# A change to a kernel

A Trainium2 kernel in raw Bass. Each change is traced through the code before it is run; then its result is given, and at the end why.

## The kernel

This version passes the check below. Parts that the changes do not touch are left out, as marked.

~~~python
from contextlib import ExitStack
import numpy as np
import concourse.bass as bass
from concourse import mybir
ALU = mybir.AluOpType
ACT = mybir.ActivationFunctionType
AX = mybir.AxisListType
F32 = mybir.dt.float32
BF16 = mybir.dt.bfloat16
I32 = mybir.dt.int32
U32 = mybir.dt.uint32
U8 = mybir.dt.uint8
P = 128
# ... lines 14 to 19 left out
RING = 4
BANK = 512
def offsets(stages):
    at, first = 0, {}
    for name, count in stages:
        first[name] = at
        at += count
    return first, at
def decoder_layer(nc, x, ctxT, ctx_mask, norm1_w, norm2_w, in_wT, in_b, conv_w, conv_b, xp_wT, dt_wT, dt_b,
                  A_log, D_ssm, out_wT, out_b, write_wT, read_wT, decay, Wq, Wk, Wv, Wo,
                  Wg, bg, W1, b1, W2, b2, gamma, beta, out):
    B, T, D = x.shape
    DI = out_wT.shape[0]
    NS = A_log.shape[2]
    R = dt_wT.shape[0]
    TAPS = conv_w.shape[2]
    CD, M = ctxT.shape[1], ctxT.shape[2]
    HEADS = 16
    HD = D // HEADS
    E = Wg.shape[1]
    HID = W1.shape[2]
    TT = T // P
    KD = D // P
    KI = DI // P
    HALF = T // 2
    JT = HALF // P
    JS = JT - 1
# ... lines 47 to 50 left out
    VW = HD + 1
    assert HALF == BANK and M * 8 == BANK and KI * P == BANK
    EARLY = 4
# ... lines 54 to 66 left out
    def job_a(b, stage, j):
        return b * PER_A + (OFF_A[stage] + j)
    def job_d(b, stage, j):
        return b * PER_D + (SETUP_D + OFF_D[stage] + j)
    def bank_a(stage, j):
        return (OFF_A[stage] + j) % RING
    def bank_d(stage, j):
        return (OFF_D[stage] + j) % RING
    END_A, END_D = B * PER_A, SETUP_D + B * PER_D
    FEWEST = 2 * B * T // P
    TILES = FEWEST + 2 * E
    STEPS = B * T // P
    with ExitStack() as ctx:
        def sb(name, shape, dt=F32):
            return ctx.enter_context(nc.sbuf_tensor(name, shape, dt))
        def sem(name):
# ... lines 83 to 88 stand in the diff
        ident = sb("ident", [P, P])
        ones = sb("ones", [P, P])
        in_w_sb = sb("in_w_sb", [P, KD, 2 * DI])
        out_w_sb = sb("out_w_sb", [P, KI, D])
        xp_w_sb = sb("xp_w_sb", [P, KI, R + 2 * NS])
        dt_w_sb = sb("dt_w_sb", [R, DI])
# ... lines 95 to 103 left out
        d_sb = sb("d_sb", [P, KI])
        alog_sb = sb("alog_sb", [P, KI, NS])
        negA = sb("negA", [P, KI, NS])
# ... lines 107 to 114 left out
        mask_u8 = sb("mask_u8", [1, B, M], U8)
        mask_row = sb("mask_row", [1, B, M], BF16)
        mask_ones = sb("mask_ones", [1, P], BF16)
        ss = sb("ss", [P, TT])
        rt = sb("rt", [P, TT])
        rs = sb("rs", [P, TT])
# ... lines 121 to 127 stand in the diff
        arena = sb("arena", [P, WORDS])
        at = [0]
# ... lines 130 to 133 left out
        xin = carve(TT * D).rearrange("p (t d) -> p t d", d=D)
        x1 = carve(TT * D).rearrange("p (t d) -> p t d", d=D)
        base = carve(TT * D).rearrange("p (t d) -> p t d", d=D)
        g_flat = carve(2 * JT * DI)
# ... lines 138 to 143 stand in the diff
        pre = pre_flat.rearrange("p (k t) -> p k t", k=KI)
        uT = pre_flat[:, 0:TT * DI].rearrange("p (t d) -> p t d", d=DI)
        sm_flat = carve(2 * KI * T)
        xm = sm_flat[:, 0:KI * T].rearrange("p (k t) -> p k t", k=KI)
        gate = sm_flat[:, KI * T:2 * KI * T].rearrange("p (k t) -> p k t", k=KI)
        dt = carve(KI * T).rearrange("p (k t) -> p k t", k=KI)
# ... lines 150 to 159 stand in the diff
        series = dtu
        is_small = g_flat[:, T:T + KI * T // 4].bitcast(U8).rearrange("p (k t) -> p k t", k=KI)
        y = da_flat.rearrange("p (k t) -> p k t", k=KI)
        o2 = x2_out = g_flat[:, 0:TT * D].rearrange("p (t d) -> p t d", d=D)
        oT = xnT
        v_sb = g_flat[:, TT * D:2 * TT * D].rearrange("p (t d) -> p t d", d=D)
# ... lines 166 to 212 left out
        gamma_sb = sb("gamma_sb", [P, D])
        beta_sb = sb("beta_sb", [P, D])
# ... lines 215 to 222 stand in the diff
        wk_sb = gate[0:CP, 1, 0:2 * D].rearrange("p (c d) -> p c d", c=2)
        wv_sb = gate[0:CP, 2, 0:2 * D].rearrange("p (c d) -> p c d", c=2)
        w_loaded = sem("w_loaded")
        x_loaded = sem("x_loaded")
        act_full, act_drained = sem("act_full"), sem("act_drained")
        dve_full, dve_drained = sem("dve_full"), sem("dve_drained")
        consts_step = sem("consts_step")
        consts_ready = sem("consts_ready")
# ... lines 231 to 247 left out
        series_step = sem("series_step")
# ... lines 249 to 265 stand in the diff
        ln_stats = sem("ln_stats")
# ... lines 267 to 275 left out
        xs_zeroed = sem("xs_zeroed")
# ... lines 277 to 296 left out
        fin_root = sem("fin_root")
# ... lines 298 to 308 stand in the diff
            order_d += [("score", t + 2, n) for n in range(2) if t + 2 < TT]
# ... lines 310 to 329 left out
        loads = [
# ... lines 331 to 352 left out
            (bg_sb[:, :], bg.rearrange("(a n) -> a n", a=1).broadcast_to([P, E])),
            (gamma_sb[:, :], gamma.rearrange("(a n) -> a n", a=1).broadcast_to([P, D])),
            (beta_sb[:, :], beta.rearrange("(a n) -> a n", a=1).broadcast_to([P, D])),
# ... lines 356 to 362 stand in the diff
            engine.dma_start(w2_sb[:, r, :, :], W2[one].rearrange("a (k p) f -> p (a k) f", p=P)).then_inc(w_ready[r], 16)
            engine.dma_start(b1_sb[:, r, :], b1[one, :].broadcast_to([P, HID])).then_inc(w_ready[r], 16)
            engine.dma_start(b2_sb[:, r, :], b2[one, :].broadcast_to([P, D])).then_inc(w_ready[r], 16)
        def expert_tiles(engine, e):
            return (engine.value_load(bound[0:1, bass.ds(e, 1)], min_val=0, max_val=TILES - 1),
                    engine.value_load(bound[0:1, bass.ds(e + 1, 1)], min_val=2, max_val=TILES))
        @block.sync
        def _(sp):
            sp.sem_inc(x2_stored, 16)
            sp.dma_start(xin, x[0].rearrange("(t p) d -> p t d", p=P)).then_inc(x_loaded, 16)
            for dst, src in loads[0::2]:
                sp.dma_start(dst, src).then_inc(w_loaded, 16)
            def keep_x2(b):
                sp.wait_ge(ln_done, b * (2 * TT) + 2 * TT)
# ... lines 377 to 393 stand in the diff
            sp.wait_ge(ln_done, B * 2 * TT)
            sp.dma_start(x2[:, TT:NT - TT, :], x2_dram[TT:NT - TT].rearrange("t p d -> p t d")).then_inc(x2_middle, 16)
            sp.wait_ge(xs_sorted, 16 * 2 * NT)
            sp.wait_ge(routed, 1)
            sp.dma_start(tile_in, xs_dram[0:P, :]).then_inc(xs_loaded, 16)
            tiles = sp.value_load(bound[0:1, E:E + 1], min_val=FEWEST, max_val=TILES)
# ... lines 400 to 410 left out
        def _(pool):
# ... lines 412 to 427 left out
            pool.affine_select(out=headmask[:, :], in_=headmask[:, :], compare_op=ALU.is_ge, fill=0.0, base=HD - 1,
                               pattern=[[HD, 8]], channel_multiplier=-1).then_inc(consts_ready, 1)
            pool.affine_select(out=pairmask[:, 0:1], in_=pairmask[:, 0:1], compare_op=ALU.is_ge, fill=0.0,
                               base=M - 1, pattern=[[0, 1]], channel_multiplier=-1).then_inc(consts_ready, 1)
            pool.affine_select(out=pairmask[:, 1:2], in_=pairmask[:, 1:2], compare_op=ALU.is_ge, fill=0.0,
                               base=-M, pattern=[[0, 1]], channel_multiplier=1).then_inc(consts_ready, 1)
# ... lines 434 to 442 stand in the diff
                        pool.wait_ge(x_loaded, b * 16 + 16)
                        pool.wait_ge(w_loaded, LOADED)
                        pool.tensor_tensor(base[:, :, :], xin[:, :, :],
                                           out_b_sb[:, :].unsqueeze(1).broadcast_to([P, TT, D]), ALU.add)\
# ... lines 447 to 451 left out
                    blk = b * 2 + m
                    for f in range(KI):
                        if f >= 2:
                            pool.wait_ge(soft_exp, blk * KI + f + 1)
                            alone(pool)
                            pool.tensor_scalar(is_small[:, f, :], soft_e[:, f, :], SMALL_E, None, ALU.is_lt)\
                                .then_inc(small_found, 1)
                        pool.wait_ge(slope_ready, blk * KI + f + 1)
# ... lines 460 to 492 stand in the diff
                pool.wait_ge(base_ready, b * 2 + 1)
                alone(pool)
                pool.tensor_scalar(base[:, :, :], base[:, :, :], SHRINK, 1.0, ALU.mult, ALU.mult).then_inc(base_ready, 1)
            pool.wait_ge(xs_zeroed, ZEROED)
            pool.wait_ge(ln_done, B * 2 * TT)
# ... lines 498 to 507 left out
            def keep_results(e):
                first, end = expert_tiles(pool, e)
# ... lines 510 to 530 left out
        def _(act):
# ... lines 532 to 556 left out
            def mamba(b, m):
                blk = b * 2 + m
# ... lines 559 to 586 left out
                for j in range(2 * KI, 2 * KI + EARLY):
                    drain_in(f"in{m}", j, j)
                    if j == 2 * KI + 1:
# ... lines 590 to 596 stand in the diff
                    act.activation(soft_e[:, f, :], dt[:, f, :], ACT.Abs).then_inc(soft_abs, 1)
                def slope(f):
                    act.wait_ge(soft_exp, blk * KI + f + 1)
                    act.activation(series[:, f, :], soft_e[:, f, :], ACT.Copy, scale=1.0 / 3.0, bias=-0.5)\
# ... lines 601 to 614 left out
                for j in range(2):
                    act.wait_ge(act_full, job_a(b, f"bc{m}", j) + 1)
                    act.activation(bc[:, j * JT:(j + 1) * JT, :], psA[:, bank_a(f"bc{m}", j), 0:JT * 2 * NS]
# ... lines 618 to 640 stand in the diff
                        act.wait_ge(act_full, job_a(b, f"uT{m}", j) + 1)
                        act.activation(uT[:, half * JT:(half + 1) * JT, f * P:(f + 1) * P],
                                       psA[:, bank_a(f"uT{m}", j), :].rearrange("p (t c) -> p t c", t=JT), ACT.Copy)\
                           .then_inc(act_drained, 1)
                act.wait_ge(act_drained, job_a(b, f"late{m}", 2 * KI - EARLY) + RING)
# ... lines 646 to 669 stand in the diff
                for j in range(TT // 2):
                    drain(job_a(b, "v", j), bank_a("v", j), v_sb[:, 2 * j:2 * j + 2, :].rearrange("p t d -> p (t d)"))
# ... lines 672 to 712 left out
            with act.Fori(0, E // 2) as pair:
                for r in range(2):
                    first, end = expert_tiles(act, pair * 2 + r)
# ... lines 716 to 726 left out
        def _(pe):
# ... lines 728 to 731 left out
            def turn(b, stage, src, ready=None, first=0):
                for j in range(2 * KD):
# ... lines 734 to 737 left out
                    for t in range(JT):
                        mm = pe.transpose(psA[:, bank_a(stage, j), t * P:(t + 1) * P],
                                          src[:, half * JT + t, k * P:(k + 1) * P], ident[:, :])
                    mm.then_inc(act_full, 1)
            def product(out_ap, pairs):
                for i, (lhs, rhs) in enumerate(pairs):
                    mm = pe.matmul(out_ap, lhs, rhs, start=i == 0, stop=i == len(pairs) - 1)
                return mm
            def token_rows(bank, ps, t0, lhs, rhs, tiles):
                for r in range(2):
                    mm = product(ps[:, bank, r * D:(r + 1) * D],
# ... lines 749 to 757 left out
            for j in range(B // 2):
                claim_d(KD + j)
                for r in range(2):
                    mm = product(psD[:, KD + j, r * D:(r + 1) * D],
                                 [(ctx_sb[:, c, 2 * j + r, :], wv_sb[:, c, :]) for c in range(2)])
                mm.then_inc(dve_full, 1)
            def mamba(b, m):
                blk = b * 2 + m
                turn(b, f"xnT{m}", xn, normed, blk * TT)
                def project_in(stage, j, n):
# ... lines 768 to 771 left out
                    product(psA[:, bank_a(stage, j), :],
                            [(in_w_sb[:, k, f * P:(f + 1) * P], xnT[:, k, half * HALF:(half + 1) * HALF])
                             for k in range(KD)]).then_inc(act_full, 1)
                for j in range(2 * KI + EARLY):
                    project_in(f"in{m}", j, j)
                for j in range(2):
                    claim_a(job_a(b, f"rank{m}", j))
# ... lines 779 to 785 stand in the diff
                    f, half = j // 2, j % 2
                    pe.wait_ge(act_drained, job_a(b, f"rank{m}", half) + 1 + RING)
                    claim_d(job_d(b, f"z{m}", j))
                    pe.matmul(psD[:, bank_d(f"z{m}", j), :], dt_w_sb[:, f * P:(f + 1) * P],
                              rank_sb[:, half * HALF:(half + 1) * HALF], start=True, stop=True).then_inc(dve_full, 1)
# ... lines 791 to 799 stand in the diff
                for j in range(2 * KI):
                    f, half = j // 2, j % 2
                    pe.wait_ge(dtu_ready, blk * KI + f + 1)
                    claim_a(job_a(b, f"uT{m}", j))
                    for t in range(JT):
                        mm = pe.transpose(psA[:, bank_a(f"uT{m}", j), t * P:(t + 1) * P],
# ... lines 806 to 846 stand in the diff
                        for t in range(JT):
                            mm = pe.transpose(psD[:, bank_d(f"y{m}", j), t * P:(t + 1) * P],
# ... lines 849 to 860 stand in the diff
                turn(b, "oT", o2)
                pe.wait_ge(act_drained, job_a(b, "oT", 2 * KD) + RING)
                pe.wait_ge(blocks_ready, b * 3 + 1)
                for j in range(TT // 2):
                    claim_a(job_a(b, "v", j))
                    token_rows(bank_a("v", j), psA, 2 * j, oT[:, :, 1:T + 1], write_w_sb, KD).then_inc(act_full, 1)
                for j, (i, half) in enumerate(MEM_S):
                    lo, hi = max(P * i, half * HALF), (half + 1) * HALF
# ... lines 869 to 873 left out
                for j in range(2 * KD):
# ... lines 875 to 877 left out
                    for i in tiles:
                        lo, hi = max(P * i, half * HALF), (half + 1) * HALF
                        at0 = sm_first[(i, half)]
                        mm = pe.matmul(psA[:, bank_a("rT", j), lo - half * HALF:HALF], v_sb[:, i, k * P:(k + 1) * P],
# ... lines 882 to 980 left out
            def turn_tile(i):
                pe.wait_ge(xs_loaded, i * 16 + 16)
                pe.wait_ge(tileT_ready, i + 1)
                for k in range(KD):
                    mm = pe.transpose(psA[:, 0, k * P:(k + 1) * P],
# ... lines 986 to 993 left out
            def turn_hidden(i, d=0):
                for n in range(2):
                    pe.wait_ge(gelu_ready, i * 2 + (2 * d + n + 3))
                    pe.wait_ge(hidT_ready, i * 2 + (2 * d + n + 3))
                    for k in range(4):
                        mm = pe.transpose(psA[:, 1 + n, k * P:(k + 1) * P],
                                          act_hid[:, (4 * n + k) * P:(4 * n + k + 1) * P], ident[:, :])
                    mm.then_inc(turn_full, 1)
            def second_product(i, r, d=0):
                pe.wait_ge(y_ready, i + (d + 1))
                for n in range(2):
                    pe.wait_ge(hidT_ready, i * 2 + (2 * d + n + 5))
                    for k in range(4 * n, 4 * n + 4):
                        mm = pe.matmul(psD[:, 2, 0:D], hidT[:, k, :], w2_sb[:, r, k, :],
# ... lines 1008 to 1014 left out
            with pe.Fori(0, E // 2) as pair:
                for r in range(2):
                    first, end = expert_tiles(pe, pair * 2 + r)
# ... lines 1018 to 1028 left out
                    turn_hidden(end, -1)
                    second_product(end, r, -1)
# ... lines 1031 to 1039 stand in the diff
            dve.tensor_scalar(strip[:, :], iota_i, 0.0, None, ALU.max).then_inc(dve_setup, 1)
            dve.tensor_copy(expert_id[:, :], expert_i[:, :]).then_inc(expert_ready, 1)
            dve.wait_ge(w_loaded, LOADED)
            dve.tensor_scalar(lng[:, 4:5], lng[:, 0:1], -1.0, 0.0, ALU.mult, ALU.max).then_inc(dve_setup, 1)
            dve.wait_ge(act_setup, 4)
            dve.tensor_scalar(negA[:, :, :], alog_sb[:, :, :], -1.0, None, ALU.mult).then_inc(dve_setup, 1)
            dve.wait_ge(dve_setup, 3)
# ... lines 1047 to 1052 stand in the diff
                dve.wait_ge(dve_full, m + 1)
                dve.tensor_copy(kT[:, m, :, :].rearrange("p b m -> p (b m)"), psD[:, m, 0:B * M]).then_inc(dve_drained, 1)
            for j in range(B // 2):
                dve.wait_ge(dve_full, KD + j + 1)
                dve.tensor_copy(vdup[:, 2 * j:2 * j + 2, :].rearrange("p b d -> p (b d)"), psD[:, KD + j, :])\
                   .then_inc(dve_drained, 1)
            def mamba(b, m):
                blk = b * 2 + m
# ... lines 1061 to 1090 left out
                for f in range(KI):
# ... lines 1092 to 1101 left out
                    dve.wait_ge(soft_log, blk * KI + f + 1)
                    dve.wait_ge(series_step, done + 1)
                    alone(dve)
                    dve.copy_predicated(soft_ln[:, f, :], is_small[:, f, :], series[:, f, :]).then_inc(series_step, 1)
                    dve.wait_ge(series_step, done + 2)
# ... lines 1107 to 1155 stand in the diff
                    dve.wait_ge(dve_full, job_d(b, f"mo{m}", j) + 1)
                    ps = psD[:, bank_d(f"mo{m}", j), :].rearrange("p (t d) -> p t d", t=2)
                    if m == 0:
                        dve.tensor_tensor(x1[:, 2 * j:2 * j + 2, :], ps, base[:, 2 * j:2 * j + 2, :], ALU.add)\
                           .then_inc(dve_drained, 1)
# ... lines 1161 to 1168 left out
            def layer_norm(b, n, z, dst):
# ... lines 1170 to 1176 left out
                if n == 0:
                    dve.scalar_tensor_tensor(rs[:, :], aggr[:, :, 1], VAR_LIMIT / D, rs[:, :],
                                             op0=ALU.is_le, op1=ALU.mult).then_inc(inverse, 1)
                    dve.wait_ge(inverse, b * 5 + 5)
# ... lines 1181 to 1187 stand in the diff
                for j, (i, half) in enumerate(MEM_S):
                    lo, hi = max(P * i, half * HALF), (half + 1) * HALF
                    at0 = sm_first[(i, half)]
                    dve.wait_ge(dve_full, job_d(b, "mem", j) + 1)
                    dve.tensor_tensor(sm_flat[:, at0:at0 + hi - lo], psD[:, bank_d("mem", j), 0:hi - lo],
                                      strip[:, lo - P * i:hi - P * i], ALU.mult).then_inc(dve_drained, 1)
                for k in range(KD):
                    last = dve.tensor_tensor(kblk[:, k, :, :], kT[:, k, bass.ds(b, 1), :].broadcast_to([P, 8, M]),
                                             headmask[:, :].unsqueeze(2).broadcast_to([P, 8, M]), ALU.mult)
                last.then_inc(blocks_ready, 1)
                for r in range(2):
                    dve.tensor_scalar(vblk[:, :, r, 0:HD], vdup[:, bass.ds(b, 1), :].rearrange(
                        "p o (q r d) -> p (o q) r d", r=2, d=HD)[:, :, r, :], pairmask[:, r:r + 1], None, ALU.mult)
                    last = dve.tensor_copy(vblk[:, :, r, HD:VW], pairmask[:, r:r + 1].unsqueeze(1)
# ... lines 1202 to 1410 left out
~~~

## The check

Each version is built for the chip and then run in the instruction-level simulator with its race detector on. The run must end, and the outputs must be finite and agree with the reference within bounds. A version can fail by a data race, a semaphore race, a deadlock, NaN or inf, wrong values, a read of memory that it has not written, or a refusal by the build. The simulator fills memory that was never written with NaN and refuses most reads of bytes that still belong to an earlier tile. The race detector takes semaphore waits and drains, with what follows from them, as order. Queue order serves between TensorE's matmuls and transposes, except in the row-tile case below; on another engine it does not order a compute instruction's write after an earlier compute instruction's read, whatever the distance. It also counts as data races, when nothing orders them, two engines on one PSUM bank and 32-partition quadrant, reads included; two matmuls from different row tiles of one tiling mode into one bank and quadrant; and two Pool instructions in which different Q7 cores both read or both write the same 16 partitions, the cores being counted from each operand's start partition. A wait on an engine's compute instruction covers its earlier compute instructions. Most reads of SBUF or PSUM bytes last written under another tensor's name are refused, padding included.

## Change 1, to the kernel above

~~~diff
--- before.py
+++ after.py
@@ -83,6 +83,7 @@
             return ctx.enter_context(nc.semaphore(name))
         psA = ctx.enter_context(nc.psum_tensor("psA", [P, RING, BANK], F32))
         psD = ctx.enter_context(nc.psum_tensor("psD", [P, RING, BANK], F32))
+        c_dram = nc.dram_tensor("c_dram", (2 * B * NS, T), F32, kind="Internal").ap()
         x2_dram = nc.dram_tensor("x2_dram", (NT - TT, P, D), F32, kind="Internal").ap()
         xs_dram = nc.dram_tensor("xs_dram", ((TILES + 1) * P, D), F32, kind="Internal").ap()
         ys_dram = nc.dram_tensor("ys_dram", (TILES * P, D), F32, kind="Internal").ap()
@@ -121,7 +122,8 @@
         stats = sb("stats", [P, TT, 6])
         aggr = sb("aggr", [P, TT, 2])
         bc = sb("bc", [P, TT, 2 * NS])
-        bcol = sb("bcol", [P, 2, JT])
+        carry = sb("carry", [P, NS, KI])
+        diag_d = sb("diag_d", [P, KI, P])
         mx = sb("mx", [P, 2, 8])
         rsum = sb("rsum", [P, 2, HEADS])
         WORDS = 41100
@@ -138,6 +140,7 @@
         g = g_flat.rearrange("p (u j d) -> p u j d", u=2, j=JT)
         xn = g_flat[:, 0:TT * D].rearrange("p (t d) -> p t d", d=D)
         rank_sb = g_flat[0:R, 0:T]
+        xd_sb = g_flat[0:R + 2 * NS, 0:T]
         xnT_flat = carve(KD * (T + 1))
         xnT = xnT_flat.rearrange("p (k t) -> p k t", k=KD)
         pre_flat = carve(KI * (T + TAPS - 1))
@@ -150,10 +153,11 @@
         yT_flat = carve(TT * DI)
         yT = yT_flat.rearrange("p (t d) -> p t d", d=DI)
         h_flat = carve(2 * KI * HALF)
-        h = h_flat.rearrange("p (u k t) -> p u k t", u=2, k=KI)
+        h_ring = h_flat.rearrange("p (r t) -> p r t", t=HALF)
         dtu = h_flat.rearrange("p (k t) -> p k t", k=KI)
         da_flat = carve(2 * KI * HALF)
-        da = da_flat.rearrange("p (u k t) -> p u k t", u=2, k=KI)
+        da_ring = da_flat.rearrange("p (r t) -> p r t", t=HALF)
+        c_rows = xnT_flat[:, 0:4 * HALF].rearrange("p (r t) -> p r t", t=HALF)
         squares_out = da_flat[:, 0:TT * D].rearrange("p (t d) -> p t d", d=D)
         soft_e = da_flat.rearrange("p (k t) -> p k t", k=KI)
         soft_ln = yT_flat.rearrange("p (k t) -> p k t", k=KI)
@@ -215,8 +219,7 @@
         fstats = sb("fstats", [P, 2, TT, 6])
         faggr = sb("faggr", [P, 2, TT, 2])
         frt = sb("frt", [P, 2, 2, TT])
-        zeros = sb("zeros", [P, 4 * D])
-        weighed_h = zeros[:, :].rearrange("p (u d) -> p u d", u=2)
+        zeros = sb("zeros", [P, 2 * D])
         acc = picked[:, 0]
         iota_i = base[:, 0:T // D, :].rearrange("p t d -> p (t d)").bitcast(I32)
         ctx_sb = gate[0:CP, 0, 0:2 * B * 2 * M].rearrange("p (c b m) -> p c b m", c=2, b=B)
@@ -249,17 +252,18 @@
         gate_ready = sem("gate_ready")
         dt_ready = sem("dt_ready")
         dtu_ready = sem("dtu_ready")
-        y_zero = sem("y_zero")
-        bcol_ready = sem("bcol_ready")
-        g_ready = sem("g_ready")
+        b_by_act = sem("b_by_act")
+        b_by_pool = sem("b_by_pool")
         da_ready = sem("da_ready")
         dbu_full = sem("dbu_full")
         scanned = sem("scanned")
-        hT_full = sem("hT_full")
+        c_stored = sem("c_stored")
+        c_loaded = sem("c_loaded")
+        carried = sem("carried")
+        c_weighed = sem("c_weighed")
         summed = sem("summed")
-        c_weighed = sem("c_weighed")
-        c_added = sem("c_added")
-        gated = sem("gated")
+        y_kept = sem("y_kept")
+        diag_ready = sem("diag_ready")
         xb_ready = sem("xb_ready")
         sum01 = sem("sum01")
         base_ready = sem("base_ready")
@@ -298,11 +302,17 @@
         stored = sem("stored")
         waits_passed = sem("waits_passed")
         CONSTS = 10
-        UNITS = 2 * NS
+        CHUNKS = NS * KI
+        RUN = 2 * CHUNKS
+        DA_SLOTS = H_SLOTS = 8
+        C_SLOTS = 4
+        FILL_AHEAD, SUM_AFTER, DECAY_AHEAD, WEIGH_AFTER = 2, 6, 4, 4
         def alone(engine):
             engine.sem_inc(waits_passed, 1)
-        def unit(b, m, s, half):
-            return b * (2 * UNITS) + s * 2 + (m * UNITS + half)
+        def chunk(r):
+            half, c = divmod(r, CHUNKS)
+            n, f = divmod(c, KI)
+            return half, n, f
         order_d = [("score", 0, 0), ("score", 0, 1), ("score", 1, 0), ("score", 1, 1)]
         order_a = []
         for t in range(TT + 2):
@@ -356,7 +366,7 @@
         ] + [(ctx_sb[:, :, b, r * M:(r + 1) * M], ctxT[b].rearrange("(c p) m -> p c m", p=CP))
              for b in range(B) for r in range(2)]
         LOADED = 16 * len(loads)
-        ZEROED = 16 * (-(-(TILES + 1) // 4) + (TILES - FEWEST) // 4)
+        ZEROED = 16 * (-(-(TILES + 1) // 2) + (TILES - FEWEST) // 2)
         def load_expert(engine, e, r):
             one = bass.ds(e, 1)
             engine.dma_start(w1_sb[:, r, :, :], W1[one].rearrange("a (k p) f -> p (a k) f", p=P)).then_inc(w_ready[r], 16)
@@ -377,17 +387,32 @@
                 sp.dma_start(x2_dram[bass.ds(b * TT, TT)].rearrange("t p d -> p t d"), x2_out).then_inc(x2_stored, 16)
             sp.wait_ge(consts_ready, 1)
             rows = xs_dram.rearrange("(p r) d -> p (r d)", p=P)
-            for c in range(-(-(TILES + 1) // 4)):
-                lo, hi = c * 4 * D, min((c + 1) * 4 * D, (TILES + 1) * D)
+            for c in range(-(-(TILES + 1) // 2)):
+                lo, hi = c * 2 * D, min((c + 1) * 2 * D, (TILES + 1) * D)
                 sp.dma_start(rows[:, lo:hi], zeros[:, 0:hi - lo]).then_inc(xs_zeroed, 16)
             rows = ys_dram[FEWEST * P:TILES * P, :].rearrange("(p r) d -> p (r d)", p=P)
-            for c in range((TILES - FEWEST) // 4):
-                sp.dma_start(rows[:, c * 4 * D:(c + 1) * 4 * D], zeros[:, :]).then_inc(xs_zeroed, 16)
-            with sp.Fori(0, B - 1) as b:
-                sp.wait_ge(sum01, b + 1)
-                sp.dma_start(xin, x[bass.ds(b + 1, 1)].rearrange("a (t p) d -> p (a t) d", p=P))\
-                  .then_inc(x_loaded, 16)
-                keep_x2(b)
+            for c in range((TILES - FEWEST) // 2):
+                sp.dma_start(rows[:, c * 2 * D:(c + 1) * 2 * D], zeros[:, :]).then_inc(xs_zeroed, 16)
+            def broadcast_c(b, m):
+                blk = b * 2 + m
+                sp.wait_ge(act_drained, job_a(b, f"rank{m}", 1) + 1 + RING)
+                sp.dma_start(c_dram[blk * NS:(blk + 1) * NS, :], xd_sb[R + NS:R + 2 * NS, :]).then_inc(c_stored, 16)
+                sp.wait_ge(act_full, job_a(b, f"late{m}", 2 * KI - EARLY))
+                sp.wait_ge(c_stored, 16 * (blk + 1))
+                for v in range(2 * NS):
+                    half, n = divmod(v, NS)
+                    if v >= C_SLOTS:
+                        sp.wait_ge(c_weighed, blk * RUN + (v - C_SLOTS + 1) * KI)
+                    sp.dma_start(c_rows[:, v % C_SLOTS, :],
+                                 c_dram[blk * NS + n:blk * NS + n + 1, half * HALF:(half + 1) * HALF]
+                                 .broadcast_to([P, HALF])).then_inc(c_loaded, 16)
+            for b in range(B):
+                broadcast_c(b, 0)
+                broadcast_c(b, 1)
+                if b < B - 1:
+                    sp.wait_ge(sum01, b + 1)
+                    sp.dma_start(xin, x[b + 1].rearrange("(t p) d -> p t d", p=P)).then_inc(x_loaded, 16)
+                    keep_x2(b)
             sp.wait_ge(x2_stored, 16 * B)
             sp.wait_ge(sum01, B)
             sp.dma_start(x2[:, 0:TT, :], x2_dram[0:TT].rearrange("t p d -> p t d")).then_inc(x2_first, 16)
@@ -434,9 +459,7 @@
             pool.wait_ge(act_setup, 5)
             pool.affine_select(out=strip[:, :], in_=strip[:, :], compare_op=ALU.is_ge, fill=0.0, base=-1,
                                pattern=[[1, T]], channel_multiplier=-1).then_inc(consts_ready, 1)
-            pool.sem_inc(g_ready, JT + 1)
-            pool.sem_inc(c_added, 2)
-            with pool.Fori(0, B) as b:
+            for b in range(B):
                 for m in range(2):
                     if m == 0:
                         pool.wait_ge(x2_stored, b * 16 + 16)
@@ -460,33 +483,36 @@
                         alone(pool)
                         pool.tensor_tensor(series[:, f, :], series[:, f, :], soft_e[:, f, :], ALU.mult)\
                             .then_inc(cubic_step, 1)
-                    pool.wait_ge(y_zero, blk + 1)
+                    def spread_b(v):
+                        half, n = divmod(v, NS)
+                        t = half * JT + JS
+                        if v >= 2:
+                            pool.wait_ge(dbu_full, blk * RUN + (v - 1) * KI)
+                        pool.tensor_scalar(g[:, v % 2, JS, :], uT[:, t, :], bc[:, t, n:n + 1],
+                                           1.0, ALU.mult, ALU.mult).then_inc(b_by_pool, 1)
+                    def weigh_c(r):
+                        half, n, f = chunk(r)
+                        if f == 0:
+                            pool.wait_ge(c_loaded, 16 * (blk * 2 * NS + half * NS + n + 1))
+                            if half == 0:
+                                pool.wait_ge(scanned, blk * RUN + r + KI)
+                                first = r % H_SLOTS
+                                pool.tensor_copy(carry[:, n, :].unsqueeze(2),
+                                                 h_ring[:, first:first + KI, HALF - 1:HALF]).then_inc(carried, 1)
+                                pool.wait_ge(carried, blk * NS + n + 1)
+                        pool.wait_ge(scanned, blk * RUN + r + 1)
+                        pool.tensor_tensor(h_ring[:, r % H_SLOTS, :], h_ring[:, r % H_SLOTS, :],
+                                           c_rows[:, (half * NS + n) % C_SLOTS, :], ALU.mult).then_inc(c_weighed, 1)
+                    pool.wait_ge(act_drained, job_a(b, f"uT{m}", 2 * KI) + RING)
+                    pool.wait_ge(c_stored, 16 * (blk + 1))
                     alone(pool)
-                    def scale_b(s, half):
-                        u = unit(b, m, s, half)
-                        pool.wait_ge(bcol_ready, u + 1)
-                        pool.wait_ge(dbu_full, u * KI + 1)
-                        alone(pool)
-                        for j in range(JT):
-                            pool.tensor_scalar(g[:, half, j, :], uT[:, half * JT + j, :], bcol[:, half, j:j + 1],
-                                               1.0, ALU.mult, ALU.mult).then_inc(g_ready, 1)
-                    def add_last(s, half):
-                        u = unit(b, m, s, half)
-                        t = half * JT + JS
-                        pool.wait_ge(c_weighed, u + 2)
-                        pool.wait_ge(c_added, u + 1)
-                        alone(pool)
-                        pool.tensor_tensor(yT[:, t, :], yT[:, t, :], weighed_h[:, half, :], ALU.add)\
-                            .then_inc(c_added, 1)
-                    for half in range(2):
-                        pool.wait_ge(act_drained, job_a(b, f"uT{m}", 2 * KI - 1 + half) + RING)
-                        scale_b(0, half)
-                    with pool.Fori(0, NS - 1) as s:
-                        for half in range(2):
-                            scale_b(s + 1, half)
-                            add_last(s, half)
-                    for half in range(2):
-                        add_last(NS - 1, half)
+                    spread_b(0)
+                    spread_b(1)
+                    for r in range(RUN + WEIGH_AFTER):
+                        if r % KI == KI - 2 and r // KI + 1 >= 2 and r // KI + 1 < 2 * NS:
+                            spread_b(r // KI + 1)
+                        if r >= WEIGH_AFTER:
+                            weigh_c(r - WEIGH_AFTER)
                 pool.wait_ge(dve_drained, job_d(b, "mo1", TT // 2) + RING)
                 pool.wait_ge(sum01, b + 1)
                 pool.tensor_tensor(base[:, :, :], base[:, :, :], o2[:, :, :], ALU.add).then_inc(base_ready, 1)
@@ -590,7 +616,7 @@
                         silu_conv(KI - 1)
                 for j in range(2):
                     act.wait_ge(act_full, job_a(b, f"rank{m}", j) + 1)
-                    act.activation(rank_sb[:, j * HALF:(j + 1) * HALF], psA[0:R, bank_a(f"rank{m}", j), :], ACT.Copy)\
+                    act.activation(xd_sb[:, j * HALF:(j + 1) * HALF], psA[0:R + 2 * NS, bank_a(f"rank{m}", j), :], ACT.Copy)\
                        .then_inc(act_drained, 1)
                 def absolute(f):
                     act.wait_ge(dve_drained, job_d(b, f"z{m}", 2 * f + 1) + 1 + RING)
@@ -618,23 +644,24 @@
                                    .rearrange("p (t c) -> p t c", t=JT), ACT.Copy).then_inc(act_drained, 1)
                 for j in range(2 * KI - EARLY):
                     drain_in(f"late{m}", j, 2 * KI + EARLY + j)
-                def column(s, half):
-                    act.wait_ge(g_ready, unit(b, m, s, half) * JT + 1)
-                    act.activation(bcol[:, half, :], bc[:, half * JT:(half + 1) * JT, bass.ds(s, 1)]
-                                   .rearrange("p t o -> p (t o)"), ACT.Copy).then_inc(bcol_ready, 1)
-                def decays(s, half):
-                    act.wait_ge(scanned, unit(b, m, s, half) * KI + 1)
-                    alone(act)
-                    for f in range(KI):
-                        act.activation(da[:, half, f, :], dt[:, f, half * HALF:(half + 1) * HALF], ACT.Exp,
-                                       scale=negA[:, f, bass.ds(s, 1)]).then_inc(da_ready, 1)
-                def weigh_last(s, half):
-                    u = unit(b, m, s, half)
-                    act.wait_ge(hT_full, u * JT + (2 * JT + 1))
-                    act.wait_ge(c_added, u + 1)
-                    alone(act)
-                    act.activation(weighed_h[:, half, :], psA[:, JS, :], ACT.Copy,
-                                   scale=bc[:, half * JT + JS, bass.ds(s + NS, 1)]).then_inc(c_weighed, 1)
+                def spread_b(v):
+                    half, n = divmod(v, NS)
+                    if v >= 2:
+                        act.wait_ge(dbu_full, blk * RUN + (v - 1) * KI)
+                    for j in range(JS):
+                        t = half * JT + j
+                        act.activation(g[:, v % 2, j, :], uT[:, t, :], ACT.Copy, scale=bc[:, t, n:n + 1])\
+                           .then_inc(b_by_act, 1)
+                def decay(r):
+                    half, n, f = chunk(r)
+                    if r >= DA_SLOTS:
+                        act.wait_ge(scanned, blk * RUN + r - DA_SLOTS + 1)
+                    act.activation(da_ring[:, r % DA_SLOTS, :], dt[:, f, half * HALF:(half + 1) * HALF], ACT.Exp,
+                                   scale=negA[:, f, n:n + 1]).then_inc(da_ready, 1)
+                def keep_y(half):
+                    for j in range(JT):
+                        act.wait_ge(summed, blk * RUN + (half + 1) * CHUNKS)
+                        act.activation(yT[:, half * JT + j, :], psA[:, j, :], ACT.Copy).then_inc(y_kept, 1)
                 def drain_u(f):
                     for half in range(2):
                         j = 2 * f + half
@@ -646,24 +673,28 @@
                 for f in range(KI - 1):
                     drain_u(f)
                 act.wait_ge(dt_ready, blk * KI + KI)
-                column(0, 0)
                 drain_u(KI - 1)
-                decays(0, 0)
-                column(0, 1)
-                decays(0, 1)
-                act.wait_ge(xs_zeroed, ZEROED)
-                with act.Fori(0, NS - 1) as s:
-                    for half in range(2):
-                        column(s + 1, half)
-                        decays(s + 1, half)
-                        weigh_last(s, half)
-                for half in range(2):
-                    weigh_last(NS - 1, half)
+                act.wait_ge(act_drained, job_a(b, f"uT{m}", 2 * KI) + RING)
+                act.wait_ge(c_stored, 16 * (blk + 1))
+                if b == 0 and m == 0:
+                    act.wait_ge(xs_zeroed, ZEROED)
+                alone(act)
+                spread_b(0)
+                for r in range(DECAY_AHEAD):
+                    decay(r)
+                spread_b(1)
+                for r in range(RUN):
+                    if r + DECAY_AHEAD < RUN:
+                        decay(r + DECAY_AHEAD)
+                    if r % KI == KI - 1 and 2 <= r // KI + 2 < 2 * NS:
+                        spread_b(r // KI + 2)
+                    if r == CHUNKS + SUM_AFTER:
+                        keep_y(0)
+                keep_y(1)
                 act.wait_ge(act_drained, job_a(b, f"late{m}", 2 * KI - EARLY) + RING)
                 for f in range(KI):
                     act.activation(gate[:, f, :], gate[:, f, :], ACT.Silu).then_inc(gate_ready, 1)
-            act.sem_inc(c_weighed, 1)
-            with act.Fori(0, B) as b:
+            for b in range(B):
                 for m in range(2):
                     mamba(b, m)
                 turned(b, "oT", oT, shift=1)
@@ -779,7 +810,7 @@
                     for k in range(KI):
                         if j == 0:
                             pe.wait_ge(xm_ready, blk * KI + k + 1)
-                        mm = pe.matmul(psA[0:R, bank_a(f"rank{m}", j), :], xp_w_sb[:, k, 0:R],
+                        mm = pe.matmul(psA[0:R + 2 * NS, bank_a(f"rank{m}", j), :], xp_w_sb[:, k, :],
                                        xm[:, k, j * HALF:(j + 1) * HALF], start=k == 0, stop=k == KI - 1)
                     mm.then_inc(act_full, 1)
                 for j in range(2 * KI):
@@ -791,9 +822,9 @@
                 for j in range(2):
                     claim_a(job_a(b, f"bc{m}", j))
                     for t in range(JT):
-                        mm = product(psA[:, bank_a(f"bc{m}", j), t * 2 * NS:(t + 1) * 2 * NS],
-                                     [(xm[:, k, (j * JT + t) * P:(j * JT + t + 1) * P], xp_w_sb[:, k, R:R + 2 * NS])
-                                      for k in range(KI)])
+                        mm = pe.transpose(psA[:, bank_a(f"bc{m}", j), t * 2 * NS:(t + 1) * 2 * NS],
+                                          xd_sb[R:R + 2 * NS, (j * JT + t) * P:(j * JT + t + 1) * P],
+                                          ident[R:R + 2 * NS, R:R + 2 * NS])
                     mm.then_inc(act_full, 1)
                 for j in range(2 * KI - EARLY):
                     project_in(f"late{m}", j, 2 * KI + EARLY + j)
@@ -806,41 +837,48 @@
                                           dtu[:, f, (half * JT + t) * P:(half * JT + t + 1) * P], ident[:, :])
                     mm.then_inc(act_full, 1)
                 pe.wait_ge(dve_drained, job_d(b, f"z{m}", 2 * KI) + RING)
-                def inputs(s, half):
-                    u = unit(b, m, s, half)
-                    pe.wait_ge(g_ready, u * JT + (2 * JT + 1))
-                    for f in range(KI):
-                        pe.wait_ge(scanned, u * KI + (f + 2))
-                        for j in range(JT):
-                            mm = pe.transpose(psD[:, f, j * P:(j + 1) * P], g[:, half, j, f * P:(f + 1) * P], ident[:, :])
-                        mm.then_inc(dbu_full, 1)
-                def states(s, half):
-                    u = unit(b, m, s, half)
-                    pe.wait_ge(scanned, u * KI + (2 * KI + 1))
+                def fill(r):
+                    half, n, f = chunk(r)
+                    if f == 0:
+                        pe.wait_ge(b_by_act, JS * (blk * 2 * NS + r // KI + 1))
+                        pe.wait_ge(b_by_pool, blk * 2 * NS + r // KI + 1)
+                    if r >= RING:
+                        pe.wait_ge(scanned, blk * RUN + r - RING + 1)
                     for j in range(JT):
-                        if j < JS:
-                            pe.wait_ge(summed, u * JS + (j + 2))
-                        else:
-                            pe.wait_ge(c_weighed, u + 1)
+                        mm = pe.transpose(psD[:, r % RING, j * P:(j + 1) * P],
+                                          g[:, (r // KI) % 2, j, f * P:(f + 1) * P], ident[:, :])
+                    mm.then_inc(dbu_full, 1)
+                def open_y(half):
+                    for j in range(JT):
+                        if half == 1:
+                            pe.wait_ge(y_kept, blk * TT + j + 1)
                         for f in range(KI):
-                            mm = pe.transpose(psA[:, j, f * P:(f + 1) * P], h[:, half, f, j * P:(j + 1) * P], ident[:, :])
-                        mm.then_inc(hT_full, 1)
-                inputs(0, 0)
+                            pe.matmul(psA[:, j, f * P:(f + 1) * P],
+                                      xm[:, f, (half * JT + j) * P:(half * JT + j + 1) * P], diag_d[:, f, :],
+                                      start=f == 0, stop=False, skip_group_check=True)
+                def add_y(r):
+                    half, n, f = chunk(r)
+                    if r % CHUNKS == 0:
+                        open_y(half)
+                    pe.wait_ge(c_weighed, blk * RUN + r + 1)
+                    for j in range(JT):
+                        mm = pe.matmul(psA[:, j, f * P:(f + 1) * P], h_ring[:, r % H_SLOTS, j * P:(j + 1) * P], ident[:, :],
+                                       is_transpose=True, start=False, stop=n == NS - 1, skip_group_check=True)
+                    mm.then_inc(summed, 1)
                 pe.wait_ge(act_drained, job_a(b, f"uT{m}", 2 * KI) + RING)
+                if blk == 0:
+                    pe.wait_ge(diag_ready, KI)
                 alone(pe)
-                with pe.Fori(0, NS - 1) as s:
-                    inputs(s, 1)
-                    states(s, 0)
-                    inputs(s + 1, 0)
-                    states(s, 1)
-                inputs(NS - 1, 1)
-                states(NS - 1, 0)
-                states(NS - 1, 1)
-                pe.wait_ge(scanned, unit(b, m, NS - 1, 1) * KI + (2 * KI + 1))
+                for r in range(FILL_AHEAD):
+                    fill(r)
+                for r in range(RUN + SUM_AFTER):
+                    if r + FILL_AHEAD < RUN:
+                        fill(r + FILL_AHEAD)
+                    if r >= SUM_AFTER:
+                        add_y(r - SUM_AFTER)
+                pe.wait_ge(scanned, (blk + 1) * RUN)
                 for half in range(2):
-                    last = unit(b, m, NS - 1, half)
-                    pe.wait_ge(summed, last * JS + (2 * JS + 1))
-                    pe.wait_ge(c_added, last + 3)
+                    pe.wait_ge(y_kept, blk * TT + (half + 1) * JT)
                     for f in range(KI):
                         j = half * KI + f
                         claim_d(job_d(b, f"y{m}", j))
@@ -849,12 +887,10 @@
                                               yT[:, half * JT + t, f * P:(f + 1) * P], ident[:, :])
                         mm.then_inc(dve_full, 1)
                 for j in range(TT // 2):
-                    pe.wait_ge(gated, blk * (2 * KI) + (KI if j < TT // 4 else 2 * KI))
+                    pe.wait_ge(dve_drained, job_d(b, f"y{m}", KI if j < TT // 4 else 2 * KI) + RING)
                     claim_d(job_d(b, f"mo{m}", j))
                     token_rows(bank_d(f"mo{m}", j), psD, 2 * j, y, out_w_sb, KI).then_inc(dve_full, 1)
-            pe.sem_inc(hT_full, JT + 1)
-            pe.sem_inc(dbu_full, KI + 1)
-            with pe.Fori(0, B) as b:
+            for b in range(B):
                 for m in range(2):
                     mamba(b, m)
                 pe.wait_ge(dve_drained, job_d(b, "mo1", TT // 2) + RING)
@@ -1031,9 +1067,7 @@
         @block.vector
         def _(dve):
             dve.sem_inc(dve_drained, RING)
-            dve.sem_inc(scanned, KI + 1)
             dve.sem_inc(inverse, 1)
-            dve.sem_inc(summed, JS + 1)
             dve.memset(eps_sb[:, 0:1], EPS).then_inc(eps_ready, 1)
             dve.memset(eps_sb[:, 1:2], EPS * SHRINK ** 2).then_inc(eps_ready, 1)
             dve.wait_ge(consts_ready, 4)
@@ -1047,6 +1081,9 @@
             dve.tensor_scalar(lng[:, 5:6], lng[:, 4:5], lng[:, 3:4], -1.0, ALU.add, ALU.mult).then_inc(dve_setup, 1)
             dve.tensor_scalar(mask_row[:, :, :], mask_u8[:, :, :], -1.0, -MASKED, ALU.add, ALU.mult).then_inc(dve_setup, 1)
             dve.memset(mask_ones[:, :], 1.0).then_inc(dve_setup, 1)
+            dve.wait_ge(consts_ready, CONSTS)
+            for f in range(KI):
+                dve.tensor_scalar(diag_d[:, f, :], ident[:, :], d_sb[:, f:f + 1], None, ALU.mult).then_inc(diag_ready, 1)
             dve.wait_ge(expert_ready, 1)
             dve.wait_ge(consts_ready, CONSTS)
             for m in range(KD):
@@ -1107,49 +1144,25 @@
                     dve.scalar_tensor_tensor(dt[:, f, :], dt[:, f, :], 0.0, soft_ln[:, f, :],
                                              op0=ALU.max, op1=ALU.add).then_inc(dt_ready, 1)
                 times_u(KI - 1)
-                def scans(s, half):
-                    u = unit(b, m, s, half)
-                    dve.wait_ge(hT_full, u * JT + 1)
-                    if half == 1:
-                        dve.wait_ge(scanned, u * KI + (KI + 1))
-                    for f in range(KI):
-                        dve.wait_ge(da_ready, u * KI + (f + 1))
-                        dve.wait_ge(dbu_full, u * KI + (KI + f + 2))
-                        start = 0.0 if half == 0 else h[:, 0, f, HALF - 1:HALF]
-                        dve.tensor_tensor_scan(h[:, half, f, :], da[:, half, f, :], psD[:, f, :], start,
-                                               ALU.mult, ALU.add).then_inc(scanned, 1)
-                def sums(s, half):
-                    u = unit(b, m, s, half)
-                    dve.wait_ge(summed, u * JS + 1)
-                    for j in range(JS):
-                        t = half * JT + j
-                        dve.wait_ge(hT_full, u * JT + (JT + j + 2))
-                        dve.scalar_tensor_tensor(yT[:, t, :], psA[:, j, :],
-                                                 bc[:, t, bass.ds(s + NS, 1)], yT[:, t, :],
-                                                 op0=ALU.mult, op1=ALU.add).then_inc(summed, 1)
-                dve.memset(yT_flat, 0.0).then_inc(y_zero, 1)
-                dve.wait_ge(y_zero, blk + 1)
-                scans(0, 0)
-                with dve.Fori(0, NS - 1) as s:
-                    scans(s, 1)
-                    sums(s, 0)
-                    scans(s + 1, 0)
-                    sums(s, 1)
-                scans(NS - 1, 1)
-                sums(NS - 1, 0)
-                sums(NS - 1, 1)
+                for r in range(RUN):
+                    half, n, f = chunk(r)
+                    if f == 0 and half == 1:
+                        dve.wait_ge(carried, blk * NS + n + 1)
+                    if r >= H_SLOTS:
+                        dve.wait_ge(summed, blk * RUN + r - H_SLOTS + 1)
+                    dve.wait_ge(da_ready, blk * RUN + r + 1)
+                    dve.wait_ge(dbu_full, blk * RUN + r + 1)
+                    dve.tensor_tensor_scan(h_ring[:, r % H_SLOTS, :], da_ring[:, r % DA_SLOTS, :], psD[:, r % RING, :],
+                                           0.0 if half == 0 else carry[:, n, f:f + 1], ALU.mult, ALU.add)\
+                       .then_inc(scanned, 1)
                 for half in range(2):
                     cols = slice(half * HALF, (half + 1) * HALF)
                     for f in range(KI):
                         j = half * KI + f
+                        dve.wait_ge(gate_ready, blk * KI + f + 1)
                         dve.wait_ge(dve_full, job_d(b, f"y{m}", j) + 1)
-                        dve.scalar_tensor_tensor(y[:, f, cols], xm[:, f, cols], d_sb[:, f:f + 1],
-                                                 psD[:, bank_d(f"y{m}", j), :], op0=ALU.mult, op1=ALU.add)\
+                        dve.tensor_tensor(y[:, f, cols], psD[:, bank_d(f"y{m}", j), :], gate[:, f, cols], ALU.mult)\
                            .then_inc(dve_drained, 1)
-                    for f in range(KI):
-                        dve.wait_ge(dve_drained, job_d(b, f"y{m}", half * KI + f) + 1 + RING)
-                        dve.wait_ge(gate_ready, blk * KI + f + 1)
-                        dve.tensor_tensor(y[:, f, cols], y[:, f, cols], gate[:, f, cols], ALU.mult).then_inc(gated, 1)
                 if m == 0:
                     dve.wait_ge(xb_ready, b + 1)
                 for j in range(TT // 2):
@@ -1181,7 +1194,7 @@
                 for t in range(TT):
                     dve.tensor_scalar(dst[:, t, :], z[:, t, :], aggr[:, t, 0:1], rs[:, t:t + 1],
                                       ALU.subtract, ALU.mult).then_inc(ln_done, 1)
-            with dve.Fori(0, B) as b:
+            for b in range(B):
                 for m in range(2):
                     mamba(b, m)
                 dve.memset(oT[:, :, 0:1], 0.0).then_inc(blocks_ready, 1)
~~~

### Trace

1. Hunks in order.
- New DRAM tensor `c_dram`, (2·B·NS, T).
- `bcol` goes; `carry` and `diag_d` come.
- `xd_sb` overlays `g_flat`; `h_ring` and `da_ring` overlay `h_flat` and `da_flat`; `c_rows` overlays `xnT_flat`.
- `zeros` halves and `weighed_h` goes.
- Semaphores are replaced: `b_by_act`, `b_by_pool`, `c_stored`, `c_loaded`, `carried`, `c_weighed`, `y_kept`, `diag_ready`.
- Ring constants and `chunk` are added.
- SP: zeroing pieces shrink, `broadcast_c` is added, the loop is unrolled.
- Pool: `spread_b`, `weigh_c`.
- ACT: drain to `xd_sb`, `spread_b`, `decay`, `keep_y`.
- PE: joint projection, `bc` by transpose, `fill`, `open_y`, `add_y`.
- DVE: `diag_d`, scans over the ring, gating straight from PSUM.

2. Shapes. `HALF == BANK` gives HALF=512, T=1024, TT=8, JT=4, JS=3. `KI * P == BANK` gives KI=4. Two D-wide rows per bank give D=256, KD=2. The state size is taken as NS=16 for the hand runs, so CHUNKS=64 and RUN=128. Space: `diag_d` adds 512 words and `zeros` gives back 512. `carry` adds 64 and `bcol` returns 8, so growth is about 224 bytes. The total cannot be formed.

3. `bc` transposes read `xd_sb[R:R + 2 * NS, ...]`, with `ident` at the same partitions. Is the start legal? The Trainium skill's TensorE page puts operand starts at 0/32/64/96. R comes from `dt_wT.shape[0]`, which is not printed. R=32 is legal; R=16 would not be. This stays open as a risk.

4. Overlay of `xd_sb`: columns 0..1023 of `g_flat`; `is_small` takes 1024..2047, so they are disjoint. `spread_b(0)` on ACT overwrites 0..1535, Pool 1536..2047. Both first wait for the last uT drain and `c_stored` 16·(blk+1). The PE transposes of `xd_sb` precede uT, and `copy_predicated` precedes `dtu_ready`. Closed.

5. `c_rows` takes 2048 of the 2050 words of `xnT_flat`. SP waits `act_full` at the end of `late`, so the last reader of xnT is done. The next xnT write by ACT follows `keep_y(1)`, which waits for all `summed`; PE waited `c_weighed` before each. Slot reuse at v=4 waits `c_weighed` ≥ blk·RUN+4, the four weighings of v=0. Closed.

6. Who signals that a row of C has landed? SP runs `for v in range(2 * NS)`, and for v=0,1,2,3 the guard `if v >= C_SLOTS` is false. Four DMAs are issued back to back, each `.then_inc(c_loaded, 16)`. Pool waits at f==0 with `pool.wait_ge(c_loaded, 16 * (blk * 2 * NS + half * NS + n + 1))`: 16 for n=0, 32 for n=1, 48 for n=2. Does anything keep DMA 1 from feeding the wait for 16? There is no wait between DMA 0 and DMA 1. The skill's DMA page says that each copy posts its count from independently finishing engines. It also says that a wait for 16·(k+1) can pass early when later DMAs share the semaphore. Eight increments of DMA 0 and eight of DMA 1 make 16.

7. Does another wait cover it? `weigh_c(0)` waits `scanned`, `carried` and `c_loaded` only; `scanned` comes from da, dbu and carry, none dependent on the C rows. A middle trip, v=10, waits `c_weighed` ≥ 28, which leaves v=7, 8, 9 possibly in flight beside it. The last v=31 is likewise accompanied by 28..30. So partial waits are met by mixed increments throughout. `c_stored` differs: one DMA per block, and SP waits for it before the next.

8. Scan ring and deadlock. Scan r=8 waits `summed` ≥ 1. PE at iteration 6 does fill(8), then add_y(0), which needs `c_weighed` 1. Pool at loop 4 does weigh_c(0), which needs `scanned` 4. Fill(3) ran at iteration 1 and decays 0..3 ran ahead. For v=2, Pool spreads at r=6 after weigh_c(1), waiting `dbu_full` 4; ACT spreads at r=3. fill(8) at iteration 6 needs both, and neither needs add_y(0). No cycle.

9. Half change. ACT at r=70 has decayed 74 (needs `scanned` 67, so `summed` 59), then waits `summed` 64. PE iteration 69 does add_y(63). PE iteration 70 does fill(72), then open_y(1), waiting `y_kept` 1..4. Neither waits on the other backwards. The tail: add_y(127) at iteration 133, then `keep_y(1)`. Closed.

10. PSUM accumulation. `open_y` sets start at f==0, clearing that bank's bits; f=1..3 overwrite clear columns; `add_y` adds with start False. The PSUM page confines the never-adds rule to 1- and 2-byte transposes, and these are F32. xm times `diag_d` supplies the D term. PE enters psA after the uT drains; ACT reads after `summed`. psD slot r%4 is refilled after scan r-4. Disjoint in time per bank.

11. In-place weighing: the Pool copy into `carry` waits `scanned` r+4 and `carried` before the multiply. DVE half 1 waits `carried`. The slot is rewritten only after `summed`, which follows the transposes. `dtu` under the first slots is read by uT transposes that precede the first fill. Closed.

12. Gating: `y` overlays `da_flat`. DVE waits `dve_full` for the y job, and PE waited `scanned` (blk+1)·RUN, so the scan reads are over. `gate_ready` precedes the multiply. Only one tensor input is in PSUM. `diag_d` waits for ident and loads; PE waits `diag_ready` 4. Zeroing counts: 2E/2=E pieces for `ys_dram`, matching the second term of `ZEROED`.

13. Weighing. The ring protocol, waits and numerics hold. The flaw met on the first block is `c_loaded`: partial waits on one semaphore with up to four DMAs outstanding, present on every schedule as an unordered set of increments. It ranks above the unseen R alignment, which would refuse the build. The forecast is a semaphore race, with the consequent stale-row read as its data side.

Verdict before the run: it fails with a semaphore race (chance of passing: 30 in 100).

### Result

The version failed with a semaphore race.

~~~text
SemaphoreRace: Pool (I-747) waits for semaphore $135 c_loaded >= 16, which can be met by SP (I-125) (incremented it to 16) and also by SP (I-128) (incremented it to 64): on hardware the wait may pass after either.
~~~

## Trying a fix

Steps 6 and 7 found this fault: Pool's `c_loaded >= 16` counts copy I-125, yet the fourth unwaited copy, I-128, raises the same semaphore to 64. The repair must give each of the four `c_rows` slots its own count.

~~~diff
--- before.py
+++ after.py
@@ -259,5 +259,5 @@
         scanned = sem("scanned")
         c_stored = sem("c_stored")
-        c_loaded = sem("c_loaded")
+        c_loaded = [sem(f"c_loaded{i}") for i in range(4)]
         carried = sem("carried")
         c_weighed = sem("c_weighed")
@@ -406,5 +406,5 @@
                     sp.dma_start(c_rows[:, v % C_SLOTS, :],
                                  c_dram[blk * NS + n:blk * NS + n + 1, half * HALF:(half + 1) * HALF]
-                                 .broadcast_to([P, HALF])).then_inc(c_loaded, 16)
+                                 .broadcast_to([P, HALF])).then_inc(c_loaded[v % C_SLOTS], 16)
             for b in range(B):
                 broadcast_c(b, 0)
@@ -494,5 +494,6 @@
                         half, n, f = chunk(r)
                         if f == 0:
-                            pool.wait_ge(c_loaded, 16 * (blk * 2 * NS + half * NS + n + 1))
+                            v = half * NS + n
+                            pool.wait_ge(c_loaded[v % C_SLOTS], 16 * (blk * (2 * NS // C_SLOTS) + v // C_SLOTS + 1))
                             if half == 0:
                                 pool.wait_ge(scanned, blk * RUN + r + KI)
~~~

Each slot's next copy follows SP's `c_weighed` wait, hence Pool's wait for the previous row there; between blocks `act_full` carries that order through PE. Each semaphore therefore has one copy in flight. Per-block counts need 2·NS divisible by four, which NS=16 meets. Three semaphores are added. A later fault may still be hidden, most likely in the accumulating transposes or the projection's alignment, but the traced order otherwise holds. Chance of passing: 80 in 100.

The patched version passed the check.

The pass confirms that counting arrivals per `c_rows` slot removes the race, so the patch cures the fault; it was not run on a chip. All four slots can still be loading at once, so no overlap and no part of the change is given up. The transposes and the projection's alignment, which the forecast doubted, passed unaltered. The three hunks were run together, so none is proven alone. Separate counts were not the only possible repair: a wait in SP for each copy before the next would also have ordered the increments, but it would have given up the overlap of the copies.

## Why change 1 failed

An increment that a wait does not count is safe when it is ordered after that wait, or after the increments that the wait counts; the copies' shared count had neither order. Before the change, C reached its readers through `bc` and no DMA was involved.

A chip can be harmed: the Trainium skill's DMA page reports stale data on trn2 from such sharing. Pool could multiply `h_ring` by stale words; that outcome was not run.

The trace in hindsight. Step 6 decided it, with the right cause, and step 7 extended it correctly to the later rows. The phrase in step 7 that the inputs of `scanned` are "none dependent on the C rows" holds for `weigh_c(0)` of the first block, which needs only scans 0 to 3, but not for the rows from r = 8 on. From r = 8 the scan waits for `summed` ≥ blk·RUN + r − 7, which follows `c_weighed` of earlier chunks. It never covers the row being awaited, so the finding stands.

NS = 16 is assumed, since its value is not printed, and R in step 3 rests on left-out lines. The result eases the R doubt: the failing version built and reached the simulator, and the patched version passed with R untouched. That pass also agrees with the closures in steps 8 to 12.

To carry over. When a change prefetches into a ring by DMA, check whether several copies can be outstanding on one semaphore while a consumer waits for a partial total; the DMA page asks for one semaphore per in-flight slot.
